# A change to a kernel

A Trainium2 kernel in raw Bass. Each change is traced through the code before it is run; then its result is given, and at the end why.

## The inputs

The reference program's inputs, by name, type and shape:

~~~text
x: float32 [8, 112, 256]
ctx_1024: float32 [8, 375, 256]
mask_Bx1xSxS2_bk1: bool [8, 1, 112, 375]
g_xattn: float32 [1]
g_ffn: float32 [1]
L0_xattn_Wq: float32 [256, 256]
L0_xattn_bq: float32 [256]
L0_xattn_Wk: float32 [256, 256]
L0_xattn_bk: float32 [256]
L0_xattn_Wv: float32 [256, 256]
L0_xattn_bv: float32 [256]
L0_xattn_Wo: float32 [256, 256]
L0_xattn_bo: float32 [256]
L0_ffn_W1: float32 [256, 64]
L0_ffn_b1: float32 [64]
L0_ffn_W2: float32 [64, 8]
L0_ffn_b2: float32 [8]
L0_ffn_Wa: float32 [8, 256, 1024]
L0_ffn_Wb: float32 [8, 1024, 256]
~~~

## The kernel

This version passes the check below. Parts that the changes do not touch are left out, as marked.

~~~python
from contextlib import ExitStack
import concourse.bass as bass
from concourse import mybir
F32 = mybir.dt.float32
F16 = mybir.dt.float16
BF16 = mybir.dt.bfloat16
U8 = mybir.dt.uint8
U32 = mybir.dt.uint32
ALU = mybir.AluOpType
ACT = mybir.ActivationFunctionType
AX = mybir.AxisListType
B, SQ, D, SK = 8, 112, 256, 375
NH, HD = 16, 16
DT = D // 128
KC = 3
CK = SK // KC
PAIRS = NH // 2
COUPLES = PAIRS // 2
HP = PAIRS // 2
QUAD = 4 * SQ
KROW = PAIRS * SK + 8
FF, NZ, RH, TOPK = 1024, 8, 64, 3
FT = FF // 128
EPS = 1e-5
MASKED = -1e15
FLOOR = 1e14
TINY = 2.0 ** -100
KQ = SQ + 3
# ... lines 29 to 36 left out
VC = HD + 1
ST_BANKS = (2, 3)
O_BANK = 5
# ... lines 40 to 49 left out
def there(b):
    return 0 <= b < B
# ... lines 52 to 61 stand in the diff
TAIL = (("X2T", B - 2), ("OT", B - 1), ("ON", B - 1), ("OP", B - 1), ("X2T", B - 1), ("H", 1), ("L", 1), ("W", 1))
FREED = {
    "V0": lambda i: ("v_done", 2 * i + 1), "V1": lambda i: ("v_done", 2 * i + 2), "XT": lambda i: ("xt_done", i + 1),
    "X2T": lambda i: ("pooled_done", i + 1), "BO": lambda i: ("bo_ready", 1), "MX0": lambda i: ("ms_done", 2 * i + 1),
    "MX1": lambda i: ("ms_done", 2 * i + 2), "CX0": lambda i: ("cx0_done", i + 1),
# ... lines 67 to 98 left out
class Steps:
    def __init__(self, eng, sem):
        self.eng, self.sem, self.n = eng, sem, 0
    def link(self, ins):
        ins.then_inc(self.sem, 1)
        self.n += 1
        self.eng.wait_ge(self.sem, self.n)
def need(eng, sem, n):
    if n > 0:
        eng.wait_ge(sem, n)
def flamingo_layer(nc, x, ctx, mask, g_xattn, g_ffn, Wq, bq, Wk, bk, Wv, bv, Wo, bo,
                   W1, b1, W2, b2, Wa, Wb, out):
    with ExitStack() as stack:
        def sb(name, shape, dt=F32):
            return stack.enter_context(nc.sbuf_tensor(name, shape, dt))
        def sem(name):
# ... lines 115 to 121 stand in the diff
        wb = sb("wb", [128, NZ * 2 * FT * D], F16)
        stage = sb("stage", [128, RING, PART])
        wqkvo = sb("wqkvo", [128, 4, DT, D])
        bq_c = sb("bq_c", [128, DT])
# ... lines 126 to 131 left out
        b2_r = sb("b2_r", [B, NZ])
        gates = sb("gates", [128, 2])
# ... lines 134 to 145 stand in the diff
        qbd = sb("qbd", [128, 2, 2, PAIRS, SQ], F16)
        vp = sb("vp", [CK + 1, 2, KC, NH, VC])
# ... lines 148 to 154 stand in the diff
        tT = sb("tT", [128, DT * SQ])
        xr = sb("xr", [SQ, 2, D])
        x2 = sb("x2", [SQ, D])
        rows = sb("rows", [SQ, D])
        x2T = sb("x2T", [128, 2, DT * SQ], F16)
# ... lines 160 to 182 left out
        wdiag = sb("wdiag", [B, B, TOPK])
        wbc = sb("wbc", [128, B * TOPK])
# ... lines 185 to 191 stand in the diff
        wst1 = qbd[:, 0, :, :, :].rearrange("p e j f -> p (e j f)")[:, 0:CHUNK]
        ob = [kst_flat[0:SQ, 2 * FF + 2 * D * i:2 * FF + 2 * D * (i + 1)].bitcast(F32) for i in range(2)]
        rb = [xa[:], kst_flat[0:SQ, 2 * FF + 4 * D:2 * FF + 6 * D].bitcast(F32)]
        hT = stage[:].rearrange("p a f -> p (a f)")[:, 0:2 * FT * SQ].bitcast(F16).rearrange("p (a f) -> p a f", a=2)
        bank = stack.enter_context(nc.psum_tensor("bank", [128, 8, 512], F32))
        spare = Spare()
        names = ("wk_loaded wq_loaded wv_loaded wo_loaded bk_loaded bq_loaded bv_loaded const_loaded g_loaded "
# ... lines 199 to 205 stand in the diff
                 "wst_done g1_done gelu_done hthi_done htlo_done g2_done y_done r_loaded0 r_loaded1 x2b_loaded0 x2b_loaded1 out_written0 out_written1").split()
        s = {n: sem(n) for n in names}
        k_written = [s["k_written0"], s["k_written1"]]
        kq_in = [[s["kq_in00"], s["kq_in01"]], [s["kq_in10"], s["kq_in11"]]]
        rq_in = [s["rq_in0"], s["rq_in1"]]
# ... lines 211 to 215 left out
        def tile(b, g, c):
            return (b * COUPLES + g) * KC + c
# ... lines 218 to 221 left out
        def spare_bank(name):
            return bank[:, spare.bank(name), :]
# ... lines 224 to 228 left out
        def full(eng, name):
            eng.wait_ge(s["misc_full"], spare.full(name))
        block = stack.enter_context(nc.Block())
        @block.sync
        def _(sp):
            def load_x(b):
                if there(b):
                    need(sp, s["xt_done"], b)
                    sp.dma_start(xa[:, :], x[b, :, :]).then_inc(s["x_loaded"], 16)
            def load_ctx(b):
                if there(b):
                    need(sp, s["cx1_done"], b)
                    need(sp, s["cx0_done"], b)
                    for lo, hi in ((0, SQ), (SQ, CK)):
                        sp.dma_start(ctx_s[lo:hi, :, :], ctx[b, :, :].rearrange("(c r) d -> r c d", r=CK)[lo:hi, :, :]).then_inc(s["ctx_loaded"], 16)
            def load_mask(b):
                if there(b):
                    need(sp, s["mask_ready"], b)
                    sp.dma_start(mask_s[:, :], mask[b, :, :]).then_inc(s["mask_loaded"], 16)
            def write_q(b):
# ... lines 249 to 257 stand in the diff
                    sp.dma_start(k_scr[b, t, :, :, :, :].rearrange("i a j f -> j i a f"),
# ... lines 259 to 265 stand in the diff
                    for e in range(2):
                        sp.dma_start(qbd[64 * e:64 * e + 64, b % 2, e, HP * h:HP * h + HP, :].rearrange("p j f -> p (j f)"),
                                     bass.AP(q_scr.tensor, (b * DT + e) * (HD * 2 * run) + HP * h * SQ,
                                             [[run, 2 * HD], [0, 2], [1, HP * SQ]])).then_inc(kq_in[b % 2][h], 16)
            def read_k(b, h):
                if there(b):
                    need(sp, s["pe_st"], tile(b - 2, 2 * h + 2, 0))
                    need(sp, s["dve_max"], s1_no(b - 2, 4 * h + 4, 0))
                    for e in range(2):
                        sp.wait_ge(k_written[e], b * 16 + 16)
                        for i in range(2):
# ... lines 277 to 292 stand in the diff
                    sp.dma_start(xr[:, b % 2, :], x[b, :, :]).then_inc(xr_loaded[b % 2], 16)
            def store_r(b):
# ... lines 295 to 304 left out
            def load_x2(b):
                sp.wait_ge(s["x2_written"], b * 16 + 16)
                sp.dma_start(x2b[:, b % 2, :], x2_scr[b, :, :]).then_inc(x2b_loaded[b % 2], 16)
# ... lines 308 to 314 left out
            load_x(0)
            load_ctx(0)
# ... lines 317 to 336 stand in the diff
                    load_r(0)
                    sp.wait_ge(s["misc_full"], spare.full(("V1", B - 1)))
# ... lines 339 to 345 stand in the diff
            load_xr(B - 1)
            store_r(B - 2)
            sp.wait_ge(s["pe_st"], tile(B, 0, 0))
# ... lines 349 to 365 left out
        def _(pool):
# ... lines 367 to 380 left out
            def scale_part(k):
                st = stage[:, k % RING, :]
                pool.wait_ge(part_loaded[k % RING // 2], 16 * (k // RING) + 16)
                g.tensor_scalar(st, st, WSCALE, 1.0, ALU.mult, ALU.mult).then_inc(s["scaled"], 1)
# ... lines 385 to 387 left out
            def norm(ve_, nm_, rstd_, nmr_, ready, n, signal):
                pool.wait_ge(ready, n)
                chain.link(g.tensor_tensor(rstd_[:, :], ve_[:, :], half[0:SQ, :], ALU.pow))
                g.tensor_tensor(nmr_[:, :], nm_[:, :], rstd_[:, :], ALU.mult).then_inc(signal, 1)
# ... lines 392 to 397 left out
            def add_bo(b):
                if there(b):
                    pool.wait_ge(s["bo_ready"], 1)
                    pool.wait_ge(xr_loaded[b % 2], 16 * (b // 2) + 16)
                    g.tensor_tensor(xr[:, b % 2, :], xr[:, b % 2, :], bo_r[0:SQ, :], ALU.add).then_inc(s["xr_ready"], 1)
            chain.link(g.memset(half[:, :], -0.5))
            chain.link(g.memset(ident[:, :], 0.0))
            g.affine_select(out=ident[:, :], in_=ident[:, :], compare_op=ALU.not_equal, fill=1.0,
                            base=0, pattern=[[-1, 128]], channel_multiplier=1).then_inc(s["ident_ready"], 1)
            norm1(0)
# ... lines 408 to 415 stand in the diff
                            base=-CK, pattern=[[0, 1]], channel_multiplier=1).then_inc(s["ones_ready"], 1)
            pool.wait_ge(s["zeroed"], 5)
            sums = vp[:, :, KC - 1, :, HD]
            g.affine_select(out=sums, in_=sums, compare_op=ALU.not_equal, fill=SK * TINY,
                            base=-CK, pattern=[[0, 2], [0, NH]], channel_multiplier=1).then_inc(s["ones_ready"], 1)
            g.dma_start(bo_r[:, :], bass.AP(bo.tensor, 0, [[0, 128], [1, D]])).then_inc(s["const_loaded"], 16)
            g.dma_start(w1_s[:, :, :], W1.rearrange("(t p) n -> p t n", p=128)).then_inc(s["const_loaded"], 16)
            g.dma_start(w2_s[:, :], W2).then_inc(s["const_loaded"], 16)
            g.dma_start(b1_c[:, :], b1.rearrange("(p o) -> p o", o=1), allow_slow_non_contiguous=True).then_inc(s["const_loaded"], 16)
            g.dma_start(b2_r[:, :], bass.AP(b2.tensor, 0, [[0, B], [1, NZ]])).then_inc(s["const_loaded"], 16)
# ... lines 426 to 444 left out
        def _(act):
            a = nc.scalar
# ... lines 447 to 453 stand in the diff
            a.dma_start(wqkvo[:, 3, :, :], view_w(Wo)).then_inc(s["wo_loaded"], 16)
            def exp_tile(b, g, c):
                if there(b):
                    t = tile(b, g, c)
                    act.wait_ge(s["pe_st"], t + 1)
# ... lines 459 to 461 left out
                    a.activation(pT[0:CK, t % PRING, :], bank[0:CK, ST_BANKS[t % len(ST_BANKS)], 0:QUAD], ACT.Exp).then_inc(s["act_exp"], 1)
            def o_copy(b):
                if there(b):
                    act.wait_ge(s["pe_pv"], b * COUPLES + COUPLES)
                    if b > 0:
                        full(act, ("OT", b - 1))
                    a.activation(o_sb[:, :], bank[:, O_BANK, 0:QUAD], ACT.Copy).then_inc(s["act_o"], 1)
            def xt_copy(b):
                if there(b):
                    name = ("XT", b)
                    full(act, name)
                    a.activation(tT[:, :], spare_bank(name)[:, 0:DT * SQ], ACT.Copy).then_inc(s["xt_done"], 1)
            def ot_copy(b):
                if there(b):
                    name = ("ON", b)
                    full(act, name)
                    a.activation(tT[:, :], spare_bank(name)[:, 0:DT * SQ], ACT.Copy).then_inc(s["ot_done"], 1)
            def x2_hi(b):
                if there(b):
# ... lines 481 to 483 left out
                    a.activation(x2T[:, 0, :], spare_bank(name)[:, 0:DT * SQ], ACT.Copy).then_inc(s["x2hi_done"], 1)
            def mask_bias(b):
                if there(b):
                    act.wait_ge(s["mask_loaded"], b * 16 + 16)
                    need(act, s["dve_max"], s1_no(b - 1, 0, 0))
                    need(act, s["pe_st"], tile(b - 1, 0, 0))
                    if b == 0:
                        act.wait_ge(s["zeroed"], 5)
                    a.activation(maskb[0:SQ, b % 2, 0:SK], mask_s[:, :], ACT.Copy, scale=MASKED).then_inc(s["mask_ready"], 1)
            def normed(b):
                if there(b):
                    act.wait_ge(s["ln1_rstd"], b + 1)
                    a.activation(xa[:, :], xa[:, :], ACT.Identity, bias=nmr[:, :], scale=rstd[:, :]).then_inc(s["xn_done"], 1)
            def normed2(b):
                if there(b):
# ... lines 499 to 502 left out
                    a.activation(x2[:, :], xr[:, b % 2, :], ACT.Identity, bias=nmr2[:, :], scale=rstd2[:, :]).then_inc(s["x2_done"], 1)
            def v_copy(b, half_):
                if there(b):
                    name = ("V%d" % half_, b)
                    full(act, name)
                    c, n, rows_ = ((0, 2, CK), (2, 1, CK + 1))[half_]
                    at = (b % 2) * (KC * NH * VC) + c * (NH * VC)
                    if b == 0:
                        act.wait_ge(s["ones_ready"], 2)
                    a.activation(bass.AP(vp, at, [[2 * KC * NH * VC, rows_], [VC, n * NH], [1, HD]]),
                                 spare_bank(name)[0:rows_, 0:n * D].rearrange("p (h i) -> p h i", i=HD), ACT.Copy,
                                 scale=vsc[0:rows_, :]).then_inc(s["v_done"], 1)
            def tanh_gates():
# ... lines 516 to 519 left out
                wo = wqkvo[:, 3, :, :].rearrange("p t n -> p (t n)")
                a.activation(wo, wo, ACT.Copy, scale=tgate[:, 0:1]).then_inc(s["wo_scaled"], 1)
            def max_copy(b, h):
# ... lines 523 to 541 stand in the diff
            def k_hi(b, t):
                if there(b):
                    name = ("K%d" % t, b)
                    full(act, name)
                    need(act, k_written[t], b * 16)
                    a.activation(k_hl[:, t, 0, :], spare_bank(name)[:, 0:SK], ACT.Identity, bias=bk_c[:, t:t + 1]).then_inc(s["khi_done"], 1)
            def w_hi(k):
                if 0 <= k < NPART:
                    act.wait_ge(s["scaled"], k + 1)
                    a.activation(part_dst(k, 0), stage[:, k % RING, :], ACT.Copy).then_inc(s["hi_done"], 1)
            def route_hidden(g):
# ... lines 553 to 555 left out
                a.activation(h_s[:, 0:n], spare_bank(("H", g))[0:RH, 0:n], ACT.Tanh, bias=b1_c[:, :], scale=1.0 / SQ).then_inc(s["h_act"], 1)
            def route_exp(g):
                n = ROUTES[g][1]
                act.wait_ge(s["nmx_done"], g + 1)
# ... lines 560 to 590 stand in the diff
                    w_hi(k)
                if b == B - 1:
                    route_exp(0)
                exp_tile(b, 2, 0)
                exp_tile(b, 2, 1)
# ... lines 596 to 601 stand in the diff
                exp_tile(b, 3, 0)
# ... lines 603 to 608 stand in the diff
                if b == -2:
                    tanh_gates()
                if b == B - 2:
                    route_hidden(0)
            def hidden(u):
                act.wait_ge(s["wbc_done"], 1 if u // TOPK < ROUTES[1][0] else 2)
                need(act, s["g2_done"], u - 1)
                for hf in range(2):
# ... lines 617 to 619 left out
                    a.activation(h_w[:, cols], bank[:, 2 * (u % 2) + hf, 0:QUAD], ACT.Gelu_apprx_tanh, scale=1.0 / WSCALE).then_inc(s["gelu_done"], 1)
                    act.wait_ge(s["gelu_done"], 2 * u + hf + 1)
                    a.activation(hT[:, u % 2, cols], h_w[:, cols], ACT.Copy, scale=wbc[:, u:u + 1]).then_inc(s["hthi_done"], 1)
# ... lines 623 to 642 left out
        def _(dve):
            v = nc.vector
            st = Steps(dve, s["dve_step"])
            def row_max(b, p):
                if there(b):
                    if p == 0:
                        dve.wait_ge(s["mask_ready"], b + 1)
                    if p % HP == 0 and b > 0:
                        full(dve, ("MX%d" % (p // HP), b - 1))
                    for e in range(2):
                        dve.wait_ge(s["pe_s1"], s1_no(b, p, e) + 1)
                        v.tensor_tensor_reduce(out=bank[0:SQ, e, 0:SK], in0=bank[0:SQ, e, 0:SK], in1=maskb[0:SQ, b % 2, 0:SK],
                                               scale=-1.0, scalar=FLOOR, op0=ALU.add, op1=ALU.min,
                                               accum_out=peaks[:, p // 2, TOP, p % 2 * 2 + e:p % 2 * 2 + e + 1]).then_inc(s["dve_max"], 1)
            def less_upper(to, of, g):
                st.link(v.tensor_reduce(peaks[:, g:g + 2, NEG, :], uppers[:, g:g + 2, of, :, 1:2], AX.X, ALU.add, negate=True))
                return v.tensor_reduce(peaks[:, g:g + 2, to, :], bass.AP(peaks, (g * 4 + of) * 4, [[COUPLES * 16, SQ], [16, 2], [1, 4], [(NEG - of) * 4, 2]]),
                                       AX.X, ALU.add)
# ... lines 661 to 666 stand in the diff
                st.link(v.bn_stats(stat_[:, :], src))
                st.link(v.bn_aggr(mv_[:, :], stat_[:, :]))
                st.link(v.tensor_scalar(nm_[:, :], mv_[:, 0:1], -1.0, None, ALU.mult))
                v.tensor_scalar(ve_[:, :], mv_[:, 1:2], EPS, None, ALU.add).then_inc(ready, 1)
# ... lines 671 to 674 left out
            def cx_copy(b):
                if there(b):
                    name = ("CX1", b)
                    full(dve, name)
# ... lines 679 to 686 stand in the diff
                    v.scalar_tensor_tensor(out=k_hl[:, t, 1, :], in0=spare_bank(("K%d" % t, b))[:, 0:SK], scalar=bk_c[:, t:t + 1],
                                           in1=k_hl[:, t, 0, :], op0=ALU.add, op1=ALU.subtract).then_inc(s["klo_done"], 1)
            def q_lo(b):
                if there(b):
                    name = ("Q", b)
                    dve.wait_ge(s["qhi_done"], 2 * b + 2)
                    for t in range(DT):
                        ins = v.scalar_tensor_tensor(out=q_hl[:, t, 1, :], in0=spare_bank(name)[:, t * SQ:(t + 1) * SQ], scalar=bq_c[:, t:t + 1],
                                                     in1=q_hl[:, t, 0, :], op0=ALU.add, op1=ALU.subtract)
                    ins.then_inc(s["qlo_done"], 1)
            def o_rows(b):
# ... lines 698 to 704 stand in the diff
                                          src.rearrange("q g (a e) i -> q g a e i", e=2)[:, :, :, :, 0:HD],
                                          bass.AP(peaks, NEG * 4, [[COUPLES * 16, SQ], [16, COUPLES], [2, 2], [1, 2], [0, HD]]), ALU.mult)
                    ins.then_inc(s["on_done"], 1)
            def residual(b):
                if there(b):
                    name = ("OP", b)
                    full(dve, name)
                    dve.wait_ge(s["xr_ready"], b + 1)
                    v.tensor_tensor(xr[:, b % 2, :], spare_bank(name)[0:SQ, 0:D], xr[:, b % 2, :], ALU.add).then_inc(s["yo_done"], 1)
                    dve.wait_ge(s["yo_done"], b + 1)
                    layernorm_stats(xr[:, b % 2, :], stat2, mv2, ve2, nm2, s["ln2_var"])
            def result(b):
                if there(b):
                    dve.wait_ge(s["x2_done"], b + 1)
                    v.scalar_tensor_tensor(out=xr[:, b % 2, :], in0=x2[:, :], scalar=tgate[0:SQ, 1:2], in1=xr[:, b % 2, :], op0=ALU.mult,
                                           op1=ALU.add).then_inc(s["res_done"], 1)
            def x2_lo(b):
                if there(b):
                    dve.wait_ge(s["x2hi_done"], b + 1)
                    src = spare_bank(("X2T", b))[:, 0:DT * SQ]
                    v.tensor_tensor(x2T[:, 1, :], src, x2T[:, 0, :], ALU.subtract).then_inc(s["x2lo_done"], 1)
                    v.tensor_reduce(pooled[:, :, b:b + 1], src.rearrange("p (t f) -> p t f", t=DT), AX.X,
                                    ALU.add).then_inc(s["pooled_done"], 1)
            def route_logits(g):
                n = ROUTES[g][1]
                full(dve, ("L", g))
                v.tensor_tensor(lg[0:n, :], spare_bank(("L", g))[0:n, 0:NZ], b2_r[0:n, :], ALU.add).then_inc(s["lg_done"], 1)
                dve.wait_ge(s["lg_done"], g + 1)
                st.link(v.max(top[0:n, :], lg[0:n, :]))
                v.tensor_scalar(nmx[0:n, :], top[0:n, 0:1], -1.0, None, ALU.mult).then_inc(s["nmx_done"], 1)
            def route_top(g):
# ... lines 736 to 744 left out
                v.tensor_tensor(wdiag[0:n, 0:n, :], bass.AP(wz, 0, [[TOPK, n], [0, n], [1, TOPK]]),
                                bass.AP(ident, 0, [[128, n], [1, n], [0, TOPK]]), ALU.mult).then_inc(s["wdiag_done"], 1)
            def route_shares(g):
                b0, n = ROUTES[g]
                full(dve, ("W", g))
                v.tensor_copy(wbc[:, b0 * TOPK:(b0 + n) * TOPK], spare_bank(("W", g))[:, 0:n * TOPK]).then_inc(s["wbc_done"], 1)
# ... lines 751 to 754 left out
            v.memset(maskb[96:KQ, :, :], 1.0).then_inc(s["zeroed"], 1)
            v.memset(pT[96:CK + 1, :, :], 1.0).then_inc(s["zeroed"], 1)
            dve.wait_ge(s["zeroed"], 5)
# ... lines 758 to 777 stand in the diff
                row_max(n, 4)
                row_max(n, 5)
                x2_lo(b - 2)
                ln1_stats(m + 1)
                row_max(n, 6)
# ... lines 783 to 785 left out
                if b == -1:
# ... lines 787 to 789 left out
                    v.scalar_tensor_tensor(out=bo_r[0:SQ, :], in0=bo_r[0:SQ, :], scalar=tgate[0:SQ, 0:1], in1=spare_bank(("BO", 0))[0:SQ, 0:D],
                                           op0=ALU.mult, op1=ALU.add).then_inc(s["bo_ready"], 1)
                    v.tensor_scalar(tf_w[:, :], tgate[:, 1:2], 1.0 / WSCALE, None, ALU.mult).then_inc(s["tfw_done"], 1)
# ... lines 793 to 795 left out
            def copy_weights(u):
# ... lines 797 to 800 left out
                v.tensor_copy(wst3, wa[:, bass.ds(e * (4 * CHUNK), 3 * CHUNK)]).then_inc(s["wst_done"], 1)
                v.tensor_copy(wst1, wa[:, bass.ds(e * (4 * CHUNK) + 3 * CHUNK, CHUNK)]).then_inc(s["wst_done"], 1)
            def low(u):
                dve.wait_ge(s["wbc_done"], 1 if u // TOPK < ROUTES[1][0] else 2)
                for hf in range(2):
                    dve.wait_ge(s["hthi_done"], 2 * u + hf + 1)
                    cols = slice(hf * QUAD, (hf + 1) * QUAD)
                    v.scalar_tensor_tensor(out=hT[:, u % 2, (2 + hf) * QUAD:(3 + hf) * QUAD], in0=h_w[:, cols], scalar=wbc[:, u:u + 1],
                                           in1=hT[:, u % 2, cols], op0=ALU.mult, op1=ALU.subtract).then_inc(s["htlo_done"], 1)
            def put_out(b):
# ... lines 811 to 813 left out
                v.scalar_tensor_tensor(out=ob[b % 2], in0=bank[0:SQ, 4 + b % 2, 0:D], scalar=tf_w[0:SQ, :], in1=rb[b % 2],
                                       op0=ALU.mult, op1=ALU.add).then_inc(s["y_done"], 1)
# ... lines 816 to 819 left out
            dve.wait_ge(s["pe_st"], tile(B - 1, 0, 0))
# ... lines 821 to 843 left out
                    put_out(b - 1)
            put_out(B - 1)
# ... lines 846 to 852 stand in the diff
                    pe.wait_ge(s[before[0]], before[1])
                return spare_bank(name)
            def use_full(ins):
                ins.then_inc(s["misc_full"], 1)
            def s1(b, p):
                if there(b):
                    if p % HP == 0:
                        pe.wait_ge(kq_in[b % 2][p // HP], 96 * (b // 2 + 1))
                    for e in range(2):
                        need(pe, s["dve_max"], s1_no(b, p, e) - 1)
                        T.matmul(bank[0:SQ, e, 0:SK], qbd[:, b % 2, e, p, :], kst[:, b % 2, p * SK:(p + 1) * SK],
                                 start=True, stop=True).then_inc(s["pe_s1"], 1)
            def st_tile(b, g, c):
                if there(b):
                    t = tile(b, g, c)
                    need(pe, s["act_exp"], t - len(ST_BANKS) + 1)
# ... lines 869 to 876 stand in the diff
                                       kst[:, b % 2, p * SK + c * CK:p * SK + c * CK + w], qbd[:, b % 2, :, p, :],
                                       start=False, stop=(i == 1))
                    ins.then_inc(s["pe_st"], 1)
            def pv(b, g):
                if there(b):
                    pe.wait_ge(s["act_exp"], tile(b, g, 2) + 1)
# ... lines 883 to 885 left out
                    for c in range(KC):
                        k = CK + (c == KC - 1)
                        for j in range(4):
                            h = (j % 2) * PAIRS + 2 * g + j // 2
                            ins = T.matmul(bank[32 * j:32 * j + VC, O_BANK, g * SQ:(g + 1) * SQ], vp[0:k, b % 2, c, h, :],
                                           pT[0:k, tile(b, g, c) % PRING, j * SQ:(j + 1) * SQ], start=(c == 0), stop=(c == KC - 1))
                    ins.then_inc(s["pe_pv"], 1)
            def ctx_t(name, b, t):
# ... lines 894 to 896 left out
                for c in range(KC):
                    ins = T.transpose(m[:, c * CK:(c + 1) * CK], ctx_s[:, c, t * 128:(t + 1) * 128], ident[0:CK, 0:CK])
                use_full(ins)
            def k_proj(name, b, t):
                pe.wait_ge(s["wk_loaded"], 16)
                pe.wait_ge(s["cx0_done"], b + 1)
# ... lines 903 to 909 stand in the diff
                m = use(name)
# ... lines 911 to 917 stand in the diff
                pe.wait_ge(s["xn_done"], b + 1)
                m = use(name)
                for t in range(DT):
                    ins = T.transpose(m[:, t * SQ:(t + 1) * SQ], xa[:, t * 128:(t + 1) * 128], ident[0:SQ, 0:SQ])
                use_full(ins)
            def q_proj(name, b):
                pe.wait_ge(s["wq_scaled"], 1)
                pe.wait_ge(s["xt_done"], b + 1)
# ... lines 926 to 932 stand in the diff
                pe.wait_ge(s["bv_loaded"], 16)
                pe.wait_ge(s["wo_scaled"], 1)
                m = use(name)
                for t in range(DT):
                    ins = T.matmul(m[0:SQ, 0:D], bass.AP(bv_c, t, [[DT, 128], [0, SQ]]), wo_s[:, t, :], start=(t == 0), stop=(t == DT - 1))
                use_full(ins)
            def max_t(name, b, h):
                pe.wait_ge(s["rq_ready"], 1)
# ... lines 941 to 947 stand in the diff
                m = use(name)
                for g in range(COUPLES):
                    ins = T.transpose(m[0:SQ, g * 128:(g + 1) * 128], o_sb[:, g * SQ:(g + 1) * SQ], ident[:, :])
                use_full(ins)
            def o_back(name, b):
                pe.wait_ge(s["on_done"], b + 1)
                m = use(name)
                for t in range(DT):
                    ins = T.transpose(m[:, t * SQ:(t + 1) * SQ], rows[:, t * 128:(t + 1) * 128], ident[0:SQ, 0:SQ])
                use_full(ins)
            def o_proj(name, b):
# ... lines 959 to 961 left out
                for t in range(DT):
                    ins = T.matmul(m[0:SQ, 0:D], tT[:, t * SQ:(t + 1) * SQ], wo_s[:, t, :], start=(t == 0), stop=(t == DT - 1))
                use_full(ins)
            def x2_t(name, b):
                pe.wait_ge(s["x2_done"], b + 1)
                m = use(name)
                for t in range(DT):
                    ins = T.transpose(m[:, t * SQ:(t + 1) * SQ], x2[:, t * 128:(t + 1) * 128], ident[0:SQ, 0:SQ])
                use_full(ins)
            def route_h(name, g):
# ... lines 972 to 975 left out
                for t in range(DT):
                    ins = T.matmul(m[0:RH, 0:n], w1_s[:, t, :], pooled[:, t, b0:b0 + n], start=(t == 0), stop=(t == DT - 1))
# ... lines 978 to 1004 left out
            for b in range(-2, B):
                for slot in range(4):
                    st_tile(b, slot, 0)
                    s1(b + 1, 2 * slot)
# ... lines 1009 to 1015 stand in the diff
                    s1(b + 1, 2 * slot + 1)
                    for name in uses[len(first):]:
# ... lines 1018 to 1024 left out
            def first(ws, t, f):
                i = ws * DT + t
                return wst3[:, i * CHUNK + f * 128:i * CHUNK + f * 128 + 128] if i < 3 else wst1[:, f * 128:f * 128 + 128]
            def g1(u):
# ... lines 1029 to 1031 left out
                if u < 2:
                    pe.wait_ge(s["dve_max"] if u == 0 else s["act_exp"], s1_no(B, 0, 0) if u == 0 else tile(B, 0, 0))
                need(pe, s["gelu_done"], 2 * u - 2)
                pe.wait_ge(s["wst_done"], 2 * u + 2)
                for f in range(FT):
                    o = bank[:, 2 * (u % 2) + f // 4, f % 4 * SQ:f % 4 * SQ + SQ]
                    for t in range(DT):
                        for xs, ws in ((0, 0), (1, 0), (0, 1)):
                            ins = T.matmul(o, first(ws, t, f), x2b[:, b % 2, (xs * DT + t) * SQ:(xs * DT + t + 1) * SQ],
                                           start=(t == 0 and xs == 0 and ws == 0), stop=(t == DT - 1 and ws == 1))
                    if f % 4 == 3:
                        ins.then_inc(s["g1_done"], 1)
            def g2(u, e):
# ... lines 1045 to 1049 left out
                if u == TOPK:
                    pe.wait_ge(s["act_o"], B)
                o = bank[0:SQ, 4 + b % 2, 0:D]
                for f in range(FT):
                    if f % 4 == 0:
                        pe.wait_ge(s["htlo_done"], u * 2 + f // 4 + 1)
                    for hs, ws in ((0, 0), (0, 1), (1, 0)):
                        ins = T.matmul(o, hT[:, u % 2, hs * FT * SQ + f * SQ:hs * FT * SQ + (f + 1) * SQ],
                                       wb[:, bass.ds(e * (4 * CHUNK) + ws * (2 * CHUNK) + f * D, D)],
                                       start=(k == 0 and f == 0 and hs == 0 and ws == 0), stop=(k == TOPK - 1 and f == FT - 1 and hs == 1))
                ins.then_inc(s["g2_done"], 1)
# ... lines 1061 to 1078 left out
        "L0_ffn_Wa", "L0_ffn_Wb"]
def kernel(**inputs):
# ... lines 1081 to 1087 stand in the diff
        if a.dtype == np.bool_:
            a = a.reshape(B, SQ, SK)
        arrays[f"in_{name}"] = a
        args.append(nc.dram_tensor(f"in_{name}", a.shape, mybir.dt.from_np(a.dtype), kind="ExternalInput").ap())
    args.append(nc.dram_tensor("out_0", (B, SQ, D), F32, kind="ExternalOutput").ap())
# ... lines 1093 to 1095 left out
~~~

## The check

Each version is built for the chip and then run in the instruction-level simulator with its race detector on. The run must end, and the outputs must be finite and agree with the reference within bounds. A version can fail by a data race, a semaphore race, a deadlock, NaN or inf, wrong values, a read of memory that it has not written, or a refusal by the build. The simulator fills memory that was never written with NaN and refuses most reads of bytes that still belong to an earlier tile. The race detector takes semaphore waits and drains, with what follows from them, as order. Queue order serves between TensorE's matmuls and transposes, except in the row-tile case below; on another engine it does not order a compute instruction's write after an earlier compute instruction's read, whatever the distance. It also counts as data races, when nothing orders them, two engines on one PSUM bank and 32-partition quadrant, reads included; two matmuls from different row tiles of one tiling mode into one bank and quadrant; and two Pool instructions in which different Q7 cores both read or both write the same 16 partitions, the cores being counted from each operand's start partition. A wait on an engine's compute instruction covers its earlier compute instructions. Most reads of SBUF or PSUM bytes last written under another tensor's name are refused, padding included.

## Change 1, to the kernel above

~~~diff
--- before.py
+++ after.py
@@ -52,10 +52,10 @@
 def slot_uses(b, slot):
     n, m, o = b + 1, b + 2, b - 1
     every = (
-        (("MX1", b), ("V0", n), ("XT", m), ("V1", n), ("CX0", m), ("CX1", m)),
-        (("K0", m), ("K1", m), ("Q", m), ("OT", o), ("X2T", b - 2)),
-        (("MX0", n), ("ON", o)),
-        (("OP", o),),
+        (("MX1", b), ("CX0", m), ("CX1", m), ("XT", m), ("OT", o), ("K0", m)),
+        (("K1", m), ("Q", m), ("X2T", b - 2)),
+        (("MX0", n), ("V0", n), ("ON", o)),
+        (("V1", n), ("OP", o)),
     )
     more = {(B - 2, 3): ("H", 0), (B - 1, 0): ("L", 0), (B - 1, 2): ("W", 0), (-1, 3): ("BO", 0)}.get((b, slot))
     return [u for u in every[slot] if there(u[1])] + ([more] if more else [])
@@ -115,7 +115,6 @@
             return stack.enter_context(nc.semaphore(name))
         k_scr = nc.dram_tensor("k_scr", [B, DT, HD, 2, PAIRS, SK], F16).ap()
         q_scr = nc.dram_tensor("q_scr", [B, DT, 2, HD, PAIRS, SQ], F16).ap()
-        m_scr = nc.dram_tensor("m_scr", [B, 2, 12, 2, SQ], BF16).ap()
         r_scr = nc.dram_tensor("r_scr", [B, SQ, D], F32).ap()
         x2_scr = nc.dram_tensor("x2_scr", [B, 128, 2 * DT * SQ], F16).ap()
         wa = sb("wa", [128, NZ * 2 * DT * FF], F16)
@@ -134,12 +133,13 @@
         tgate = sb("tgate", [128, 2])
         tf_w = sb("tf_w", [128, 1])
         ident = sb("ident", [128, 128])
-        rq = sb("rq", [KQ, 2, QUAD], BF16)
+        rq = sb("rq", [KQ, 2, 4, 2, SQ], BF16)
+        wq_p = sb("wq_p", [128, DT * DT, HD, PAIRS])
         vsc = sb("vsc", [CK + 1, 1])
         half = sb("half", [128, 1])
         one = sb("one", [B, 1])
         ctx_s = sb("ctx_s", [CK, KC, D])
-        ctxT = sb("ctxT", [128, DT, SK + 1])
+        ctxT = sb("ctxT", [128, 2, DT, SK + 1])
         k_hl = sb("k_hl", [128, DT, 2, SK], F16)
         q_hl = sb("q_hl", [128, DT, 2, SQ], F16)
         kst = sb("kst", [128, 2, PAIRS * SK], F16)
@@ -148,7 +148,7 @@
         pT = sb("pT", [CK + 1, PRING, QUAD])
         mask_s = sb("mask_s", [SQ, SK], U8)
         maskb = sb("maskb", [KQ, 2, SK], BF16)
-        ms = sb("ms", [12, 2, SQ], BF16)
+        ms = sb("ms", [12, 2, 2, SQ], BF16)
         peaks = sb("peaks", [SQ, COUPLES, 4, 4])
         o_sb = sb("o_sb", [128, QUAD])
         xa = sb("xa", [SQ, D])
@@ -185,7 +185,7 @@
         idx_row = sb("idx_row", [1, B * TOPK], U32)
         TOP, MID, LOW, NEG = 0, 1, 2, 3
         uppers = peaks[:].rearrange("q g i j -> q (g i j)").bitcast(BF16).rearrange("q (g i j o) -> q g i j o", g=COUPLES, i=4, o=2)
-        x2b = ctxT[:].rearrange("p a f -> p (a f)")[:, 0:2 * DT * SQ].bitcast(F16).rearrange("p (a f) -> p a f", a=2)
+        x2b = ctxT[:].rearrange("p i a f -> p (i a f)")[:, 0:2 * DT * SQ].bitcast(F16).rearrange("p (a f) -> p a f", a=2)
         kst_flat = kst[:].rearrange("p a f -> p (a f)")
         h_w = kst_flat[:, 0:2 * FT * SQ].bitcast(F32)
         wst3 = wqkvo[:, 0:3, :, :].rearrange("p n t d -> p (n t d)").bitcast(F16)
@@ -199,7 +199,7 @@
                  "ident_ready rq_ready ones_ready zeroed gates_ready wq_scaled wo_scaled bo_ready tfw_done x_loaded ctx_loaded mask_loaded xr_loaded0 xr_loaded1 "
                  "k_written0 k_written1 q_written kq_in00 kq_in01 kq_in10 kq_in11 r_written x2_written "
                  "part_loaded0 part_loaded1 part_loaded2 scaled hi_done lo_done "
-                 "pe_s1 pe_st pe_pv misc_full dve_max act_exp act_o parts_done ms_done m_written rq_in0 rq_in1 xr_ready "
+                 "pe_s1 pe_st pe_pv misc_full dve_max act_exp act_o parts_done ms_done rq_in0 rq_in1 xr_ready "
                  "v_done xt_done pooled_done cx0_done cx1_done qhi_done qlo_done khi_done klo_done on_done ot_done yo_done "
                  "mask_ready ln1_var ln1_rstd xn_done ln2_var ln2_rstd x2_done x2hi_done x2lo_done res_done pool_chain dve_step "
                  "h_act lg_done nmx_done e_done idx_done wdiag_done wbc_done idx_loaded "
@@ -249,9 +249,8 @@
                 if there(b):
                     for a in range(2):
                         sp.wait_ge(s["qlo_done" if a else "qhi_done"], b + 1 if a else 2 * b + 2)
-                        for t in range(DT):
-                            sp.dma_start(q_scr[b, t, a, :, :, :].rearrange("i j f -> j i f"),
-                                         q_hl[:, t, a, :]).then_inc(s["q_written"], 16)
+                        sp.dma_start(q_scr[b, :, a, :, :, :].rearrange("t i j f -> (i j) t f"),
+                                     q_hl[:, :, a, :]).then_inc(s["q_written"], 16)
             def write_k(b, t):
                 if there(b):
                     sp.wait_ge(s["klo_done"], b * 2 + t + 1)
@@ -259,7 +258,7 @@
                                  k_hl[:, t, :, :]).then_inc(k_written[t], 16)
             def read_q(b, h):
                 if there(b):
-                    sp.wait_ge(s["q_written"], b * 64 + 64)
+                    sp.wait_ge(s["q_written"], b * 32 + 32)
                     need(sp, s["pe_st"], tile(b - 2, 2 * h + 2, 0))
                     need(sp, s["dve_max"], s1_no(b - 2, 4 * h + 4, 0))
                     run = PAIRS * SQ
@@ -277,16 +276,12 @@
                             sp.dma_start(kst[64 * e + 32 * i:64 * e + 32 * i + 32, b % 2, HP * h * SK:HP * (h + 1) * SK],
                                          bass.AP(k_scr.tensor, (b * DT + e) * (HD * 2 * PAIRS * SK) + HP * h * SK,
                                                  [[PAIRS * SK, HD * 2], [1, HP * SK]])).then_inc(kq_in[b % 2][h], 16)
-            def write_max(b, h):
+            def move_max(b, h):
                 if there(b):
                     sp.wait_ge(s["ms_done"], 2 * b + h + 1)
-                    sp.dma_start(m_scr[b, h, :, :, :], ms[:, :, :]).then_inc(s["m_written"], 16)
-            def move_max(b, g):
-                if there(b):
-                    sp.wait_ge(s["m_written"], 16 * (2 * b + g // 2 + 1))
-                    need(sp, s["pe_st"], tile(b, g, 0) - KC)
-                    sp.dma_start(rq[SQ:KQ, g % 2, :].rearrange("c (j q) -> c j q", j=4),
-                                 m_scr[b, g // 2, :, g % 2, :].rearrange("(c j) q -> c j q", j=4)).then_inc(rq_in[g % 2], 16)
+                    need(sp, s["pe_st"], tile(b - 1, 2 * h + 2, 0))
+                    sp.dma_start(rq[SQ:KQ, h, :, :, :].rearrange("c j g q -> c (j g q)"),
+                                 ms[:, h, :, :].rearrange("r g q -> r (g q)")).then_inc(rq_in[h], 16)
             def load_xr(b):
                 if there(b):
                     need(sp, s["r_written"], b * 16 - 16)
@@ -317,20 +312,17 @@
             sp.dma_start(wqkvo[:, 2, :, :], view_w(Wv)).then_inc(s["wv_loaded"], 16)
             for b in range(-2, B):
                 n, m, o = b + 1, b + 2, b - 1
+                read_k(n, 1)
+                read_q(n, 1)
                 move_max(b, 1)
-                read_q(n, 1)
-                read_k(n, 1)
-                write_max(b, 1)
                 load_xr(o)
+                load_ctx(m + 1)
+                load_x(m + 1)
                 load_mask(m)
-                load_x(m + 1)
-                load_ctx(m + 1)
-                move_max(b, 2)
                 write_k(m, 0)
                 write_k(m, 1)
-                move_max(b, 3)
                 write_q(m)
-                write_max(n, 0)
+                move_max(n, 0)
                 if b == B - 1:
                     store_index(0)
                     sp.wait_ge(s["xt_done"], B)
@@ -339,7 +331,6 @@
                     load_x2(0)
                     load_x2(1)
                 read_k(m, 0)
-                move_max(n, 0)
                 read_q(m, 0)
                 store_r(b - 2)
                 store_x2(b - 2)
@@ -408,8 +399,8 @@
             for k in range(0, RING, 2):
                 load_parts(k)
             pool.wait_ge(s["ident_ready"], 1)
-            g.tensor_copy(rq[0:SQ, :, :].rearrange("p i (j f) -> p (i j) f", f=SQ),
-                          bass.AP(ident, 0, [[128, SQ], [0, 8], [1, SQ]])).then_inc(s["rq_ready"], 1)
+            g.tensor_copy(rq[0:SQ, :, :, :, :].rearrange("p h j g f -> p (h j g) f"),
+                          bass.AP(ident, 0, [[128, SQ], [0, 16], [1, SQ]])).then_inc(s["rq_ready"], 1)
             chain.link(g.memset(one[:, :], 1.0))
             chain.link(g.memset(vsc[:, :], 1.0))
             g.affine_select(out=vsc[:, :], in_=vsc[:, :], compare_op=ALU.not_equal, fill=TINY,
@@ -447,7 +438,8 @@
             for n, w, name in ((0, Wq, "wq_loaded"), (1, Wk, "wk_loaded")):
                 a.dma_start(wqkvo[:, n, :, :], view_w(w)).then_inc(s[name], 16)
             a.dma_start(bk_c[:, :], bk.rearrange("(t p) -> p t", p=128), allow_slow_non_contiguous=True).then_inc(s["bk_loaded"], 16)
-            a.dma_start(bq_c[:, :], bq.rearrange("(t p) -> p t", p=128), allow_slow_non_contiguous=True).then_inc(s["bq_loaded"], 16)
+            for t in range(DT):
+                a.dma_start(bq_c[:, t:t + 1], bass.AP(bq.tensor, t * 128, [[1, HD], [HD, PAIRS], [1, 1]]), allow_slow_non_contiguous=True).then_inc(s["bq_loaded"], 16)
             a.dma_start(bv_c[:, :], bv.rearrange("(t p) -> p t", p=128), allow_slow_non_contiguous=True).then_inc(s["bv_loaded"], 16)
             a.dma_start(gates[:, 0:1], bass.AP(g_xattn.tensor, 0, [[0, 128], [1, 1]])).then_inc(s["g_loaded"], 16)
             a.dma_start(gates[:, 1:2], bass.AP(g_ffn.tensor, 0, [[0, 128], [1, 1]])).then_inc(s["g_loaded"], 16)
@@ -523,19 +515,19 @@
                 if there(b):
                     name = ("MX%d" % h, b)
                     full(act, name)
-                    need(act, s["m_written"], 16 * (2 * b + h))
-                    a.activation(ms[0:12, :, :].rearrange("r c q -> r (c q)"),
+                    need(act, rq_in[h], 16 * b)
+                    a.activation(ms[:, h, :, :].rearrange("r g q -> r (g q)"),
                                  spare_bank(name).bitcast(BF16)[0:12, 0:2 * SQ], ACT.Copy).then_inc(s["ms_done"], 1)
             def cx_copy(b):
                 if there(b):
                     name = ("CX0", b)
                     full(act, name)
-                    a.activation(ctxT[:, 0, 0:SK], spare_bank(name)[:, 0:SK], ACT.Copy, accum_out=ctxT[:, 0, SK:SK + 1]).then_inc(s["cx0_done"], 1)
+                    a.activation(ctxT[:, b % 2, 0, 0:SK], spare_bank(name)[:, 0:SK], ACT.Copy, accum_out=ctxT[:, b % 2, 0, SK:SK + 1]).then_inc(s["cx0_done"], 1)
             def q_hi(b):
                 if there(b):
                     name = ("Q", b)
                     full(act, name)
-                    need(act, s["q_written"], b * 64)
+                    need(act, s["q_written"], b * 32)
                     for t in range(DT):
                         a.activation(q_hl[:, t, 0, :], spare_bank(name)[:, t * SQ:(t + 1) * SQ], ACT.Identity,
                                      bias=bq_c[:, t:t + 1]).then_inc(s["qhi_done"], 1)
@@ -560,31 +552,28 @@
                 a.activation(ez[0:n, :], lg[0:n, :], ACT.Exp, bias=nmx[0:n, :], accum_out=zs[0:n, :]).then_inc(s["e_done"], 1)
             normed(0)
             act.wait_ge(s["wq_loaded"], 16)
-            wq = wqkvo[:, 0, :, :].rearrange("p t n -> p (t n)")
-            a.activation(wq, wq, ACT.Copy, scale=HD ** -0.5).then_inc(s["wq_scaled"], 1)
+            a.activation(wq_p[:, :, :, :], wqkvo[:, 0, :, :].rearrange("p k (t j i) -> p (k t) i j", t=DT, i=HD), ACT.Copy, scale=HD ** -0.5).then_inc(s["wq_scaled"], 1)
             for b in range(-2, B):
                 n, m, o = b + 1, b + 2, b - 1
                 exp_tile(b, 0, 0)
                 exp_tile(b, 0, 1)
                 max_copy(b, 1)
+                cx_copy(m)
                 o_copy(o)
                 exp_tile(b, 0, 2)
-                v_copy(n, 0)
                 xt_copy(m)
-                v_copy(n, 1)
-                cx_copy(m)
+                if b == -2:
+                    act.wait_ge(s["bq_loaded"], 32)
+                    a.activation(bq_c[:, :], bq_c[:, :], ACT.Copy, scale=HD ** -0.5).then_inc(s["wq_scaled"], 1)
+                    act.wait_ge(s["wq_scaled"], 2)
+                    act.wait_ge(s["bk_loaded"], 16)
                 for k in parts_at(b, 0):
                     w_hi(k)
+                k_hi(m, 0)
                 normed2(b - 2)
                 exp_tile(b, 1, 0)
                 exp_tile(b, 1, 1)
                 exp_tile(b, 1, 2)
-                if b == -2:
-                    act.wait_ge(s["bq_loaded"], 16)
-                    a.activation(bq_c[:, :], bq_c[:, :], ACT.Copy, scale=HD ** -0.5).then_inc(s["wq_scaled"], 1)
-                    act.wait_ge(s["wq_scaled"], 2)
-                    act.wait_ge(s["bk_loaded"], 16)
-                k_hi(m, 0)
                 k_hi(m, 1)
                 q_hi(m)
                 for k in parts_at(b, 1):
@@ -596,6 +585,7 @@
                 max_copy(n, 0)
                 exp_tile(b, 2, 2)
                 x2_hi(b - 2)
+                v_copy(n, 0)
                 ot_copy(o)
                 for k in parts_at(b, 2):
                     w_hi(k)
@@ -603,6 +593,7 @@
                 exp_tile(b, 3, 1)
                 exp_tile(b, 3, 2)
                 mask_bias(m)
+                v_copy(n, 1)
                 for k in parts_at(b, 3):
                     w_hi(k)
                 normed(m + 1)
@@ -661,6 +652,7 @@
             def split_max(b, h):
                 if there(b):
                     dve.wait_ge(s["dve_max"], s1_no(b, 4 * h + 4, 0))
+                    need(dve, s["on_done"], b - 1)
                     st.link(less_upper(MID, TOP, 2 * h))
                     less_upper(LOW, MID, 2 * h).then_inc(s["parts_done"], 1)
             def layernorm_stats(src, stat_, mv_, ve_, nm_, ready):
@@ -679,8 +671,8 @@
                     if b == 0:
                         dve.wait_ge(s["ident_ready"], 1)
                     src = spare_bank(name)[:, 0:SK]
-                    v.tensor_tensor_reduce(out=ctxT[:, 1, 0:SK], in0=src, in1=bass.AP(half, 0, [[1, 128], [0, SK]]), scale=-2.0, scalar=0.0, op0=ALU.mult, op1=ALU.add,
-                                           accum_out=ctxT[:, 1, SK:SK + 1]).then_inc(s["cx1_done"], 1)
+                    v.tensor_tensor_reduce(out=ctxT[:, b % 2, 1, 0:SK], in0=src, in1=bass.AP(half, 0, [[1, 128], [0, SK]]), scale=-2.0, scalar=0.0, op0=ALU.mult, op1=ALU.add,
+                                           accum_out=ctxT[:, b % 2, 1, SK:SK + 1]).then_inc(s["cx1_done"], 1)
             def k_lo(b, t):
                 if there(b):
                     dve.wait_ge(s["khi_done"], b * 2 + t + 1)
@@ -698,7 +690,7 @@
                 if there(b):
                     name = ("OT", b)
                     full(dve, name)
-                    dve.wait_ge(s["parts_done"], min(2 * b + 5, 2 * B))
+                    dve.wait_ge(s["parts_done"], min(2 * b + 4, 2 * B))
                     src = spare_bank(name)[0:SQ, :].rearrange("q (g j i) -> q g j i", j=4, i=32)
                     st.link(v.reciprocal(peaks[:, :, NEG, :].rearrange("q g (j o) -> q g j o", o=1), src[:, :, :, HD:HD + 1]))
                     ins = v.tensor_tensor(bass.AP(rows, 0, [[D, SQ], [2 * HD, COUPLES], [HD, 2], [D // 2, 2], [1, HD]]),
@@ -758,20 +750,20 @@
             for b in range(-2, B):
                 n, m, o = b + 1, b + 2, b - 1
                 row_max(n, 0)
+                cx_copy(m)
                 row_max(n, 1)
-                cx_copy(m)
                 if b == B - 1:
                     route_logits(0)
                 row_max(n, 2)
-                row_max(n, 3)
-                split_max(n, 0)
+                o_rows(o)
                 if b == -2:
                     dve.wait_ge(s["wq_scaled"], 2)
                     dve.wait_ge(s["bk_loaded"], 16)
                 k_lo(m, 0)
+                row_max(n, 3)
+                split_max(n, 0)
                 k_lo(m, 1)
                 q_lo(m)
-                o_rows(o)
                 result(b - 2)
                 if b == B - 1:
                     route_top(0)
@@ -846,7 +838,7 @@
         @block.tensor
         def _(pe):
             T = nc.tensor
-            wq_s, wk_s, wv_s, wo_s = (wqkvo[:, n, :, :] for n in range(4))
+            wk_s, wv_s, wo_s = (wqkvo[:, n, :, :] for n in range(1, 4))
             def use(name):
                 before = spare.before(name)
                 if before:
@@ -869,8 +861,9 @@
                     o = bank[:, ST_BANKS[t % len(ST_BANKS)], 0:QUAD]
                     w = 128 if c < KC - 1 else CK
                     if c == 0:
-                        pe.wait_ge(rq_in[g % 2], 16 * (2 * b + g // 2 + 1))
-                    T.matmul(o[0:w, :], maskb[0:KQ, b % 2, c * CK:c * CK + w], rq[0:KQ, g % 2, :], start=True, stop=False)
+                        pe.wait_ge(rq_in[g // 2], 16 * b + 16)
+                    T.matmul(o[0:w, :].rearrange("k (j q) -> k j q", j=4), maskb[0:KQ, b % 2, c * CK:c * CK + w], rq[0:KQ, g // 2, :, g % 2, :],
+                             start=True, stop=False)
                     for i in range(2):
                         p = 2 * g + i
                         ins = T.matmul(o[0:w, i * 2 * SQ:(i + 1) * 2 * SQ].rearrange("k (e q) -> k e q", e=2),
@@ -903,7 +896,7 @@
                 pe.wait_ge(s["cx1_done"], b + 1)
                 m = use(name)
                 for kt in range(DT):
-                    ins = T.matmul(m[:, 0:SK], wk_s[:, kt, t * 128:(t + 1) * 128], ctxT[:, kt, 0:SK], start=(kt == 0), stop=(kt == DT - 1))
+                    ins = T.matmul(m[:, 0:SK], wk_s[:, kt, t * 128:(t + 1) * 128], ctxT[:, b % 2, kt, 0:SK], start=(kt == 0), stop=(kt == DT - 1))
                 use_full(ins)
             def v_proj(name, b, half_):
                 pe.wait_ge(s["wv_loaded"], 16)
@@ -911,7 +904,7 @@
                 for c in ((0, 1), (2,))[half_]:
                     k = CK + (c == KC - 1)
                     for kt in range(DT):
-                        ins = T.matmul(m[0:k, (c % 2) * D:(c % 2 + 1) * D], ctxT[:, kt, c * CK:c * CK + k], wv_s[:, kt, :],
+                        ins = T.matmul(m[0:k, (c % 2) * D:(c % 2 + 1) * D], ctxT[:, b % 2, kt, c * CK:c * CK + k], wv_s[:, kt, :],
                                        start=(kt == 0), stop=(kt == DT - 1))
                 use_full(ins)
             def x_t(name, b):
@@ -926,7 +919,7 @@
                 m = use(name)
                 for t in range(DT):
                     for kt in range(DT):
-                        ins = T.matmul(m[:, t * SQ:(t + 1) * SQ], wq_s[:, kt, t * 128:(t + 1) * 128], tT[:, kt * SQ:(kt + 1) * SQ],
+                        ins = T.matmul(m[:, t * SQ:(t + 1) * SQ], wq_p[:, kt * DT + t, :, :].rearrange("p i j -> p (i j)"), tT[:, kt * SQ:(kt + 1) * SQ],
                                        start=(kt == 0), stop=(kt == DT - 1))
                 use_full(ins)
             def bv_out(name, b):
@@ -941,7 +934,7 @@
                 pe.wait_ge(s["parts_done"], 2 * b + h + 1)
                 m = use(name).bitcast(BF16)
                 for i in range(2):
-                    ins = T.transpose(m[0:12, i * SQ:(i + 1) * SQ], uppers[:, 2 * h + i, 0:3, :, 1].rearrange("q c j -> q (c j)"), rq[0:SQ, 0, 0:SQ])
+                    ins = T.transpose(m[0:12, i * SQ:(i + 1) * SQ], uppers[:, 2 * h + i, 0:3, :, 1].rearrange("q c j -> q (c j)"), rq[0:SQ, 0, 0, 0, :])
                 use_full(ins)
             def o_t(name, b):
                 pe.wait_ge(s["act_o"], b + 1)
@@ -1009,7 +1002,7 @@
                     st_tile(b, slot, 1)
                     pv(b if slot else b - 1, (slot - 1) % COUPLES)
                     uses = slot_uses(b, slot)
-                    first = [u for u in uses if u[0] in ("MX0", "MX1")]
+                    first = [u for u in uses if u[0] in ("MX0", "MX1", "CX0", "CX1")]
                     for name in first:
                         put(name)
                     st_tile(b, slot, 2)
@@ -1081,7 +1074,7 @@
     import numpy as np
     import concourse.bacc as bacc
     from concourse.bass_utils import run_bass_kernel_spmd as run
-    nc = bacc.Bacc("TRN2", target_bir_lowering=False, num_devices=1)
+    nc = bacc.Bacc("TRN2", target_bir_lowering=False, num_devices=1, dynamic_dma_scratch_size=8192)
     arrays, args = {}, []
     for name in _INS:
         a = np.ascontiguousarray(inputs[name])
~~~

### Trace

1. Hunks in order.
- `slot_uses`: CX0/CX1/OT/K0 move into slot 0, V0 to slot 2, V1 to slot 3.
- `m_scr` and `m_written` go; `write_max` and `move_max` merge into one SBUF-to-SBUF DMA `ms` → `rq`.
- Shapes: `rq` [115,2,4,2,112], `ms` [12,2,2,112], `ctxT` two slots, new `wq_p`; `x2b` is re-derived from `ctxT`.
- `write_q`: one DMA per `a`; the `q_written` unit per batch becomes 32.
- SP queue order changes; the Pool copy into `rq` is 16 blocks.
- ACT: `bq_c` loaded by two DMAs, Wq permuted into `wq_p`, bias scaling earlier, V copies later.
- DVE: `cx_copy`, `o_rows` earlier; `split_max` waits `on_done`.
- PE operands follow the new shapes; CX0/CX1 join `first`.
- The build gets `dynamic_dma_scratch_size=8192`.

2. Space per partition. `wq_p` 4·16·8·4 = 2048 bytes. `rq` 1792 → 3584, +1792. `ctxT` 3008 → 6016, +3008. `ms` 448 → 896, +448. Growth is 7296 bytes. The Trainium skill puts the descriptor scratch at 16 KiB per partition (SBUF page); a setting of 8192 would return 8192. The net is 896 bytes less, so the old fit carries over if the argument sets that carveout. Whether 8 KiB suffices for the Pool DMAs is not decided by printed lines; `load_parts` is left out.

3. Does the permuted Q agree with K? `wq_p` takes column t·128 + j·16 + i to position i·8 + j, so `q_hl` partition is i·8+j. The bias AP `[[1, HD], [HD, PAIRS], [1, 1]]` at t·128 yields bq[t·128+16j+i] in the same order. The store `"t i j f -> (i j) t f"` puts it at `q_scr[b,t,a,i,j,:]`; i has stride 8·112 and j 112, so (i j) merges. `read_q` still takes row a·16+i, each twice: partition (a·16+i)·2+rep within the 64. K lands at 32·copy + 2i + a'. So 32·a + 2i + rep meets the K row with the same i and a' = rep; every hi/lo product is present. The layout holds.

4. Counts for Q. Two DMAs of 16 give 32 per batch. `read_q` waits `b * 32 + 32`, and `q_hi` waits `b * 32` before overwriting `q_hl`. Batch b+1's DMAs need `qhi_done` 2b+4, behind that wait, so they cannot fill batch b's count. `q_lo` waits `qhi_done` 2b+2 and is covered. `bq_loaded` reaches 32 by two DMAs, and the in-place scaling waits for 32.

5. Is `wq_p` ready and legal? The ACT input is `p (k t) i j`: k stride 256 and t stride 128 merge, giving a partition dim and three free dims. It signals `wq_scaled` 1, which `q_proj` waits for. The bias reaches `wq_scaled` 2, and ACT waits for 2 itself before `q_hi`. DVE's wait for 2 moved ahead of `k_lo(0, 0)`, still before `q_lo`.

6. The new `move_max`. Source `ms[:, h]` is [12,224], row r = 4c+j by the transpose of `"q c j -> q (c j)"`. Destination is [3,896] in order (j g q). Stream order c, j, g, q agrees on both sides; 2688 elements each. Could a non-leading dim step partitions, which the Trainium skill's DMA rules warn mis-addresses? Each side as written has partitions in dim 0 only. Unequal shapes across the sides already appear in `read_q`, [64,448] against [32,2,448]. That the builder keeps both SBUF patterns unsplit is not printed; this is the remaining doubt.

7. Hazards on `rq` and `ms`. `move_max(b,h)` waits `ms_done` 2b+h+1 and `pe_st` tile(b-1,2h+2,0), so both St couples that read `rq` half h are finished. For b=0 that value is at most zero and nothing was read. Middle, b=3, h=1: `ms_done` 8, `pe_st` 36. `max_copy(3,1)` waits `rq_in[1]` 48, three moves. The PE waits 16b+16 = 64. Only one move per semaphore is in flight. The PE operand `rq[0:KQ, g // 2, :, g % 2, :]` is [115,4,112], matching the output viewed as (j q). Pool's 16 blocks fill rows 0..111 of both halves.

8. `ctxT` slots. `cx_copy(m)` writes slot m%2, last read by V1(m-2) = V1(b), in slot 3 of iteration b-1. It waits for CX0(m) or CX1(m) on the PE, issued after V1(b), and matmuls complete in program order. V0/V1(n) read the other slot, for which K0(n) already waited both `cx` counts. Both slots are written, column SK included, before use. `x2b` needs 448 of slot 0's 752 words, last used by batch 6; `load_x2` follows the wait on V1(B-1).

9. V moved late. `vp` slot n%2 was last read by pv(n-2,3), in PE slot 0 before V0(n). `pv(n, 0)` waits `act_exp` for exp(n,0,2), which follows `v_copy(n, 1)` on ACT, so the new values are ordered.

10. `peaks` NEG. `o_rows(b-1)` now precedes `split_max(b+1,0)`. It waits `parts_done` 2(b-1)+4 = 2b+2, that is `split_max(b,1)` from the previous iteration; the old 2b+3 would have locked DVE. Then `split_max(b+1)` waits `on_done` b, reached by that `o_rows`. NEG is not in the transposes' `0:3`. The last o_rows caps at 2B = 16.

11. Deadlock, iteration b. PE issues st(b,0,0), s1(n,0), st(b,0,1), pv(b-1,3), MX1, CX0, CX1, then st(b,0,2), s1(n,1), XT, OT, K0. ACT: two exps, `max_copy`, `cx_copy`, `o_copy`, third exp, `xt_copy`, `k_hi`. OT needs `o_copy`, fed by pv(b-1,3) already issued. K0 needs `cx1`, behind row_max(n,0) only. Slot 1's Q, if it reuses OT's bank, needs `o_rows` after row_max(n,2); s1(n,2) is issued earlier. In slot 2, ON after X2T needs `x2_lo` behind row_max(n,5); s1(n,5) precedes the non-`first` uses. ACT's `x2_hi` precedes `v_copy(n,0)`. The `Spare` class is left out; rotations of two and three banks both close on this order.

12. SP queue. `read_k(n,1)` needs all of batch b-1's St and maxima, fed by `move_max(b-1,1)` a trip earlier. `load_ctx` and `load_x` need slot 0 copies; `move_max(n,0)` needs slot 2. Nothing earlier depends on a later SP line: at b=-2 only CX0, CX1, XT gate, and at b=7 `move_max(7,1)` serves st(7,2,0). `tT`: `xt_copy` follows the prior OP on PE, and `ot_copy` follows Q, so both rewrites are ordered.

13. Weighing. No certain fault was found. The riskiest new access is the SBUF-to-SBUF `move_max`, closed by `need(sp, s["pe_st"], tile(b - 1, 2 * h + 2, 0))` and `need(act, rq_in[h], 16 * b)`. Residual risk lies in its reshaped pattern and the halved scratch. A pass is forecast.

Verdict before the run: it passes the check (chance of passing: 77 in 100).

### Result

The version passed the check.

## Why change 1 passed

A near version deadlocked:

~~~text
DeadlockException: Deadlock detected!
simulate(): machine quiescent with 34 timeline(s) still parked — deadlock:
  core 0 I-1145: parked on SemWait { wait: SyncWait { sync_type: semaphore, id: 141, ant_name: Some("misc_full"), wait_mode: sem_ge_imm, wait_value: Some(34), wait_reg: None }, receive_overhead_ns: 4 }
  core 0 I-185: parked on SemWait { wait: SyncWait { sync_type: semaphore, id: 158, ant_name: Some("klo_done"), wait_mode: sem_ge_imm, wait_value: Some(7), wait_reg: None }, receive_overhead_ns: 0 }
[cut]
~~~

From that version to this one:

~~~diff
--- before.py
+++ after.py
@@ -653,4 +653,5 @@
                 if there(b):
                     dve.wait_ge(s["dve_max"], s1_no(b, 4 * h + 4, 0))
+                    need(dve, s["on_done"], b - 1)
                     st.link(less_upper(MID, TOP, 2 * h))
                     less_upper(LOW, MID, 2 * h).then_inc(s["parts_done"], 1)
@@ -690,5 +691,5 @@
                     name = ("OT", b)
                     full(dve, name)
-                    dve.wait_ge(s["parts_done"], min(2 * b + 5, 2 * B))
+                    dve.wait_ge(s["parts_done"], min(2 * b + 4, 2 * B))
                     src = spare_bank(name)[0:SQ, :].rearrange("q (g j i) -> q g j i", j=4, i=32)
                     st.link(v.reciprocal(peaks[:, :, NEG, :].rearrange("q g (j o) -> q g j o", o=1), src[:, :, :, HD:HD + 1]))
~~~

The easiest place to break was DVE's own queue. The change moves `o_rows(o)` ahead of `split_max(n, 0)`. In trip b, `o_rows(b-1)` may then ask only for counts already produced: `parts_done` 2(b-1)+4 = 2b+2, all of batches 0 to b.

The near version kept `min(2 * b + 5, 2 * B)`, that is 2b+3, a count that comes from `split_max(b+1, 0)`, later on the same queue. First case: trip 1, `o_rows(0)` waits for 5 with 4 reached. `k_lo(3, 0)` stands behind it, so `klo_done` stays at 6. The message's wait for `klo_done` 7 is `write_k(3, 0)`, which fits. The `misc_full` wait of 34 is likely downstream; the cut message does not name the DVE wait.

Before the change `split_max(n, 0)` preceded `o_rows(o)`, so 2b+3 was met. The rule is from the code: a wait met only by a later instruction of its own in-order queue never ends.

The other added line, `need(dve, s["on_done"], b - 1)`, orders `split_max(b+1, 0)`'s write of NEG after `o_rows(b-1)`'s last use of it. A version with the new count but without that line is not run.

The trace in hindsight. The forecast was right. Step 10 decided it: "the old 2b+3 would have locked DVE" is the near version's deadlock. Step 12 has one false phrase, "at b=-2 only CX0, CX1, XT gate": SP also waits there for `klo_done` 1 and 2 in `write_k` and for `qhi_done` 2 and `qlo_done` 1 in `write_q`; these come from ACT and DVE, so its finding stands. Step 1 is false in part: CX0 and CX1 were already in slot 0 and only come earlier there, so only OT and K0 move into it. Step 5's "moved ahead of `k_lo(0, 0)`" misleads: DVE's wait already stood just before `k_lo(m, 0)` and moves with it. No finding rests on either.

Step 10's "`split_max(b,1)` from the previous iteration" rests on a left-out call. Step 11 rests on the left-out `Spare` rotation, step 2 on the scratch argument's meaning and the left-out `load_parts`. The pass settles in the simulator that the build fits and that the `ms` to `rq` move of step 6 is accepted, with outputs that agree with the reference; it settles nothing about the chip.

To carry over. When a consumer is moved ahead of a producer on the same in-order queue, recount its semaphore threshold from what is already issued there, and check that the producer now waits for the consumer before rewriting the scratch they share.
